# Setup phase reordered: activation-table preload, later bias-vector loads on the Activation queue, and the t_bias diagonal reduction placed later in the Vector stream

A Trainium2 kernel in raw Bass, reviewed for correctness before it was run.

## The reference

~~~python
import numpy as np
import jax
import jax.numpy as jnp
def _softmax(x, axis=-1):
    return jax.nn.softmax(x, axis=axis)
def _gelu(x):
    return jax.nn.gelu(x, approximate=True)
def _silu(x):
    return jax.nn.silu(x)
def _sigmoid(x):
    return jax.nn.sigmoid(x)
def _layernorm(x, axis=-1, eps=1e-5):
    m = jnp.mean(x, axis=axis, keepdims=True)
    v = jnp.var(x, axis=axis, keepdims=True)
    return (x - m) / jnp.sqrt(v + eps)
def _scatter_add(tgt, idx, src, axis=0):
    return tgt.at[idx].add(src)
def _segment_sum(src, seg, n):
    return jax.ops.segment_sum(src, seg, n)
kernel_name = 'mk_conv_seq_d1_conv_nchw512_364b45'
def setup_inputs(seed: int = 0):
    np.random.seed(seed)
    _w = jnp.asarray
    def _rec_inputs():
        import jax
        import jax.numpy as jnp
        _gk = jax.random.key(seed)
        x = 7.22e-05 + 1 * jax.random.normal(jax.random.fold_in(_gk, 1), (16, 512, 32, 32), jnp.float32)
        return x
    x = _rec_inputs()
    def _L0_conv_setup():
        import jax, jax.numpy as jnp
        import numpy as np
        NUM_GROUPS = 32
        EPS = 1e-06
        def group_norm(x, gamma, beta):
            B, C, H, W = x.shape
            xg = x.reshape(B, NUM_GROUPS, C // NUM_GROUPS, H, W)
            mean = jnp.mean(xg, axis=(2, 3, 4), keepdims=True)
            var = jnp.var(xg, axis=(2, 3, 4), keepdims=True)
            xn = ((xg - mean) * jax.lax.rsqrt(var + EPS)).reshape(B, C, H, W)
            return xn * gamma[None, :, None, None] + beta[None, :, None, None]
        def conv1x1(x, w, b):
            return jnp.einsum('oc,bchw->bohw', w, x) + b[None, :, None, None]
        key = jax.random.key(seed)
        ks = jax.random.split(key, 10)
        B, C, H, W = (16, 512, 32, 32)
        s = 1.0 / np.sqrt(C)
        inp = {'hidden_states': jax.random.normal(ks[0], (B, C, H, W), dtype=jnp.float32), 'norm_gamma': jnp.ones((C,), dtype=jnp.float32), 'norm_beta': jnp.zeros((C,), dtype=jnp.float32), 'wq': jax.random.normal(ks[1], (C, C), dtype=jnp.float32) * s, 'bq': jnp.zeros((C,), dtype=jnp.float32), 'wk': jax.random.normal(ks[2], (C, C), dtype=jnp.float32) * s, 'bk': jnp.zeros((C,), dtype=jnp.float32), 'wv': jax.random.normal(ks[3], (C, C), dtype=jnp.float32) * s, 'bv': jnp.zeros((C,), dtype=jnp.float32), 'wo': jax.random.normal(ks[4], (C, C), dtype=jnp.float32) * s, 'bo': jnp.zeros((C,), dtype=jnp.float32)}
        return inp
    _L0_conv_all = _L0_conv_setup()
    _L0_conv_in = {k: v for k, v in _L0_conv_all.items() if k in ('norm_gamma', 'norm_beta', 'wq', 'bq', 'wk', 'bk', 'wv', 'bv', 'wo', 'bo', )}
    del _L0_conv_all
    return {
        "x": x,
        "L0_conv_norm_gamma": _L0_conv_in["norm_gamma"],
        "L0_conv_norm_beta": _L0_conv_in["norm_beta"],
        "L0_conv_wq": _L0_conv_in["wq"],
        "L0_conv_bq": _L0_conv_in["bq"],
        "L0_conv_wk": _L0_conv_in["wk"],
        "L0_conv_bk": _L0_conv_in["bk"],
        "L0_conv_wv": _L0_conv_in["wv"],
        "L0_conv_bv": _L0_conv_in["bv"],
        "L0_conv_wo": _L0_conv_in["wo"],
        "L0_conv_bo": _L0_conv_in["bo"],
    }
def reference(x, L0_conv_norm_gamma, L0_conv_norm_beta, L0_conv_wq, L0_conv_bq, L0_conv_wk, L0_conv_bk, L0_conv_wv, L0_conv_bv, L0_conv_wo, L0_conv_bo):
    import jax
    import jax.numpy as jnp
    def _L0_conv_ref(hidden_states, norm_gamma, norm_beta, wq, bq, wk, bk, wv, bv, wo, bo):
        import jax, jax.numpy as jnp
        import numpy as np
        NUM_GROUPS = 32
        EPS = 1e-06
        def group_norm(x, gamma, beta):
            B, C, H, W = x.shape
            xg = x.reshape(B, NUM_GROUPS, C // NUM_GROUPS, H, W)
            mean = jnp.mean(xg, axis=(2, 3, 4), keepdims=True)
            var = jnp.var(xg, axis=(2, 3, 4), keepdims=True)
            xn = ((xg - mean) * jax.lax.rsqrt(var + EPS)).reshape(B, C, H, W)
            return xn * gamma[None, :, None, None] + beta[None, :, None, None]
        def conv1x1(x, w, b):
            return jnp.einsum('oc,bchw->bohw', w, x) + b[None, :, None, None]
        residual = hidden_states
        h = group_norm(hidden_states, norm_gamma, norm_beta)
        q = conv1x1(h, wq, bq)
        k = conv1x1(h, wk, bk)
        v = conv1x1(h, wv, bv)
        B, C, H, W = q.shape
        N = H * W
        qf = q.reshape(B, C, N)
        kf = k.reshape(B, C, N)
        vf = v.reshape(B, C, N)
        scale = float(C) ** (-0.5)
        attn = jnp.einsum('bci,bcj->bij', qf, kf) * scale
        attn = jax.nn.softmax(attn, axis=2)
        out = jnp.einsum('bcj,bij->bci', vf, attn).reshape(B, C, H, W)
        out = conv1x1(out, wo, bo)
        return residual + out
    def _gn(v, G=32, eps=1e-5):
        B_, C_, H_, W_ = v.shape
        g = v.reshape(B_, G, C_ // G, H_, W_)
        m = jnp.mean(g, axis=(2, 3, 4), keepdims=True)
        s = jnp.var(g, axis=(2, 3, 4), keepdims=True)
        return ((g - m) / jnp.sqrt(s + eps)).reshape(v.shape)
    def _ln_c(v, eps=1e-6):
        m = jnp.mean(v, axis=1, keepdims=True)
        s = jnp.var(v, axis=1, keepdims=True)
        return (v - m) / jnp.sqrt(s + eps)
    def _ln_t(v, eps=1e-5):
        m = jnp.mean(v, axis=-1, keepdims=True)
        s = jnp.var(v, axis=-1, keepdims=True)
        return (v - m) / jnp.sqrt(s + eps)
    def _to_tokens(v):
        B_, C_, H_, W_ = v.shape
        return v.reshape(B_, C_, H_ * W_).transpose(0, 2, 1)
    def _from_tokens(t, like):
        B_, C_, H_, W_ = like.shape
        return t.transpose(0, 2, 1).reshape(B_, C_, H_, W_)
    x = _L0_conv_ref(x, L0_conv_norm_gamma, L0_conv_norm_beta, L0_conv_wq, L0_conv_bq, L0_conv_wk, L0_conv_bk, L0_conv_wv, L0_conv_bv, L0_conv_wo, L0_conv_bo)
    return x
_drawn_inputs = setup_inputs
def setup_inputs(seed=0):
    import zlib
    import numpy as np
    out = dict(_drawn_inputs(seed))
    spreads = {'L0_conv_norm_gamma': (1.0, 0.2),
     'L0_conv_norm_beta': (0.0, 0.1),
     'L0_conv_bq': (0.0, 0.8),
     'L0_conv_bk': (0.0, 0.8),
     'L0_conv_bv': (0.0, 0.1),
     'L0_conv_bo': (0.0, 0.1)}
    factors = {}
    for name, (base, spread) in spreads.items():
        noise = np.random.default_rng([zlib.crc32(name.encode()), seed]).standard_normal(out[name].shape)
        drawn = base * np.exp(spread * noise) if base else spread * noise
        out[name] = jnp.asarray(drawn.astype(out[name].dtype))
    for name, factor in factors.items():
        out[name] = (out[name] * factor).astype(out[name].dtype)
    return out
~~~

## The kernel before

This version passed the check below.

~~~python
from contextlib import ExitStack
import concourse.bass as bass
from concourse import mybir
F32 = mybir.dt.float32
F32R = mybir.dt.float32r
ALU = mybir.AluOpType
ACT = mybir.ActivationFunctionType
MAX_ALL = bass.bass_isa.ReduceOp.max
ADD_ALL = bass.bass_isa.ReduceOp.add
P = 128
GROUPS = 32
EPS = 1e-6
def attention_program(nc, x, gamma, beta, wq, bq, wk, wv, bv, wo, bo, out):
    B, C, H, W = x.shape
    N = H * W
    KC = C // P
    NJ = N // P
    HALF = N // 2
    CG = C // GROUPS
    SCALE = float(C) ** -0.5
    PIECES = N * KC // HALF
    assert HALF == 512 and C == 512 and NJ == 2 * KC and P % CG == 0 and B % 2 == 0 and B >= 4
    x_d = x.rearrange("b (k p) h w -> b p k (h w)", p=P)
    out_d = out.rearrange("b (k p) h w -> b k p (h w)", p=P)
    w_d = {n: a.rearrange("(k p) n -> p k n", p=P) for n, a in (("q", wq), ("k", wk), ("v", wv), ("o", wo))}
    vec_d = [a.rearrange("(k p) -> p k", p=P) for a in (gamma, beta, bq, bo)]
    with ExitStack() as ctx:
        def sb(name, shape, dt=F32):
            return ctx.enter_context(nc.sbuf_tensor(name, [P, *shape], dt))
        def sem(name):
            return ctx.enter_context(nc.semaphore(name))
        wkq_hi, wkq_lo = sb("wkq_hi", [KC, C], F32R), sb("wkq_lo", [KC, C], F32R)
        wov_hi, wov_lo = sb("wov_hi", [KC, C], F32R), sb("wov_lo", [KC, C], F32R)
        h_hi, h_lo = sb("h_hi", [KC, N], F32R), sb("h_lo", [KC, N], F32R)
        t_hi, t_lo = sb("t_hi", [KC, HALF], F32R), sb("t_lo", [KC, HALF], F32R)
        v_hi, v_lo = sb("v_hi", [NJ, C], F32R), sb("v_lo", [NJ, C], F32R)
        p_hi, p_lo = sb("p_hi", [NJ, HALF], F32R), sb("p_lo", [NJ, HALF], F32R)
        xt = sb("xt", [2, KC, N])
        scores = sb("scores", [NJ, HALF])
        stage = sb("stage", [2, HALF])
        run_max, all_max = sb("run_max", [HALF]), sb("all_max", [HALF])
        run_sum, inv_sum = sb("run_sum", [HALF]), sb("inv_sum", [HALF])
        ident, group_mean = sb("ident", [P]), sb("group_mean", [P])
        vecs = sb("vecs", [4, KC])
        gamma_s, beta_s, bq_s, bo_s = (vecs[:, n, :] for n in range(4))
        t_bias, out_bias, wo_bv = sb("t_bias", [KC]), sb("out_bias", [KC]), sb("wo_bv", [KC])
        bn = sb("bn", [PIECES, 6])
        chan = sb("chan", [KC, 2])
        mean_g, diff, spread = sb("mean_g", [KC]), sb("diff", [KC]), sb("spread", [KC])
        var_g, rstd, minus_half = sb("var_g", [KC]), sb("rstd", [KC]), sb("minus_half", [KC])
        h_scale, h_shift, shift0 = sb("h_scale", [KC]), sb("h_shift", [KC]), sb("shift0", [KC])
        wq_raw, wk_raw = scores[:, 0:KC, :], scores[:, KC:2 * KC, :]
        raw = xt[:, 1, :, :].rearrange("p k n -> p (k n)")
        wv_raw = raw[:, 0:KC * C].rearrange("p (k n) -> p k n", k=KC)
        wo_raw = raw[:, KC * C:2 * KC * C].rearrange("p (k n) -> p k n", k=KC)
        wq_hi, wq_lo, wk_hi, wk_lo = v_hi[:, 0:KC, :], v_lo[:, 0:KC, :], v_hi[:, KC:NJ, :], v_lo[:, KC:NJ, :]
        wv_hi, wv_lo, wot_hi, wot_lo = p_hi[:, 0:KC, :], p_lo[:, 0:KC, :], p_hi[:, KC:NJ, :], p_lo[:, KC:NJ, :]
        bv_rows, wo_bv_terms = stage[:, 0, :], stage[:, 1, :]
        wk_bq_terms, t_bias_rows = run_max[:], all_max[:]
        bank = [ctx.enter_context(nc.psum_tensor(f"bank{n}", [P, 512], F32)) for n in range(8)]
        def t_bank(half, c):
            return bank[4 * half + c]
        def v_bank(j):
            return bank[(4 + j) % 8]
        def s_bank(half, j):
            return bank[j if half else (4 + j) % 8]
        def o_bank(half, c):
            return bank[4 * half + c]
        MEAN_BANK, VAR_BANK = bank[3], bank[4]
        wv_in, wo_in, vec_in, bv_in = (sem(n) for n in ("wv_in", "wo_in", "vec_in", "bv_in"))
        wk_in = [sem(f"wk_in{o}") for o in range(KC)]
        wq_in = [sem(f"wq_in{o}") for o in range(KC)]
        x0_in = [sem(f"x0_in{k}") for k in range(KC)]
        x_in = [sem("x_in0"), sem("x_in1")]
        out_stored = [sem("out_stored0"), sem("out_stored1")]
        consts_set, max_all, sum_all, rstd_set = (sem(n) for n in ("consts_set", "max_all", "sum_all", "rstd_set"))
        reduce_begun = sem("reduce_begun")
        wkq_summed, wov_summed, wo_turned = (sem(n) for n in ("wkq_summed", "wov_summed", "wo_turned"))
        t_summed, v_summed, s_summed, o_summed = (sem(n) for n in ("t_summed", "v_summed", "s_summed", "o_summed"))
        mean_summed, var_summed, p_used = (sem(n) for n in ("mean_summed", "var_summed", "p_used"))
        wk_high, wq_high, wv_high, wot_high, wkq_high, wov_high = (
            sem(n) for n in ("wk_high", "wq_high", "wv_high", "wot_high", "wkq_high", "wov_high"))
        t_high, v_high, h_high, p_high, s_copied, exp_set = (
            sem(n) for n in ("t_high", "v_high", "h_high", "p_high", "s_copied", "exp_set"))
        wk_split, wq_split, wv_split, wot_split, wkq_split, wov_split = (
            sem(n) for n in ("wk_split", "wq_split", "wv_split", "wot_split", "wkq_split", "wov_split"))
        bq_step, bq_summed, bv_used, diagonals_set, biases_set, t_split, v_split, h_split, p_split = (
            sem(n) for n in ("bq_step", "bq_summed", "bv_used", "diagonals_set", "biases_set", "t_split", "v_split", "h_split", "p_split"))
        max_step, centred, sum_step, inv_set = (sem(n) for n in ("max_step", "centred", "sum_step", "inv_set"))
        bn_set, chan_set, mean_step, spread_set, var_set, scale_step, h_full = (
            sem(n) for n in ("bn_set", "chan_set", "mean_step", "spread_set", "var_set", "scale_step", "h_full"))
        o_scaled, o_done = sem("o_scaled"), sem("o_done")
        block = ctx.enter_context(nc.Block())
        def images(engine, batch):
            with engine.Fori(0, B - 2, 2) as b:
                batch(b, 0, True)
                batch(b + 1, 1, True)
            batch(B - 2, 0, True)
            batch(B - 1, 1, False)
        def count(b, per_image, step):
            return b * per_image + step
        @block.sync
        def _(sp):
            for o in range(KC):
                sp.dma_start(wk_raw[:, o, :], w_d["k"][:, o, :]).then_inc(wk_in[o], 16)
                sp.dma_start(wq_raw[:, o, :], w_d["q"][:, o, :]).then_inc(wq_in[o], 16)
            sp.dma_start(wo_raw, w_d["o"]).then_inc(wo_in, 16)
            sp.dma_start(wv_raw, w_d["v"]).then_inc(wv_in, 16)
            for k in range(KC):
                sp.dma_start(xt[:, 0, k, :], x_d[0][:, k, :]).then_inc(x0_in[k], 16)
            for s in range(2):
                sp.sem_inc(out_stored[s], 16)
            def batch(b, par, more):
                if more:
                    sp.wait_ge(o_done, count(b, 8, 8))
                    sp.dma_start(xt[:, 1 - par, :, :], x_d[b + 1]).then_inc(x_in[1 - par], 16)
                for n in range(2 * KC):
                    half, c = divmod(n, KC)
                    sp.wait_ge(o_done, count(b, 8, 8 + n + 1))
                    sp.dma_start(out_d[b, c, :, half * HALF:(half + 1) * HALF],
                                 stage[:, n % 2, :]).then_inc(out_stored[n % 2], 16)
            images(sp, batch)
            for s in range(2):
                sp.wait_ge(out_stored[s], 16 * (1 + B * KC))
        @block.gpsimd
        def _(pool):
            nc.gpsimd.memset(ident[:], 0.0).then_inc(consts_set, 1)
            nc.gpsimd.memset(group_mean[:], 1.0 / CG).then_inc(consts_set, 1)
            nc.gpsimd.memset(minus_half[:], -0.5).then_inc(consts_set, 1)
            pool.wait_ge(consts_set, 3)
            nc.gpsimd.affine_select(out=ident[:], in_=ident[:], compare_op=ALU.not_equal, fill=1.0, base=0,
                                    pattern=[[-1, P]], channel_multiplier=1).then_inc(consts_set, 1)
            blocks = group_mean[:].rearrange("p (g d) -> p g d", d=CG)
            nc.gpsimd.affine_select(out=blocks, in_=blocks, compare_op=ALU.is_ge, fill=0.0, base=0,
                                    pattern=[[-CG, P // CG], [0, CG]], channel_multiplier=1).then_inc(consts_set, 1)
            pool.wait_ge(consts_set, 5)
            nc.gpsimd.affine_select(out=blocks, in_=blocks, compare_op=ALU.is_ge, fill=0.0, base=CG - 1,
                                    pattern=[[CG, P // CG], [0, CG]], channel_multiplier=-1).then_inc(consts_set, 1)
            pool.wait_ge(bq_step, KC)
            nc.gpsimd.partition_all_reduce(t_bias_rows, wk_bq_terms, P, ADD_ALL).then_inc(bq_summed, 1)
            for o in range(KC):
                pool.wait_ge(wv_high, o + 1)
                nc.gpsimd.tensor_tensor(wv_lo[:, o, :], wv_raw[:, o, :], wv_hi[:, o, :].bitcast(F32),
                                        ALU.subtract).then_inc(wv_split, 1)
            def deviation(b):
                pool.wait_ge(var_set, count(b, 1, 1))
                nc.gpsimd.tensor_tensor(rstd[:], var_g[:], minus_half[:], ALU.pow).then_inc(rstd_set, 1)
            deviation(0)
            def batch(b, par, more):
                for half in range(2):
                    pool.wait_ge(max_step, count(b, 2 * (NJ - 1), (half + 1) * (NJ - 1)))
                    pool.sem_inc(reduce_begun, 1)
                    nc.gpsimd.partition_all_reduce(all_max[:], run_max[:], P, MAX_ALL).then_inc(max_all, 1)
                    if half and more:
                        deviation(b + 1)
                    pool.wait_ge(sum_step, count(b, 2 * (NJ - 1), (half + 1) * (NJ - 1)))
                    pool.wait_ge(o_scaled, count(b, 8, 8 + half * KC))
                    pool.sem_inc(reduce_begun, 1)
                    nc.gpsimd.partition_all_reduce(inv_sum[:], run_sum[:], P, ADD_ALL).then_inc(sum_all, 1)
            images(pool, batch)
        @block.tensor
        def _(pe):
            def product(o, a_hi, a_lo, b_hi, b_lo, start, stop):
                nc.tensor.matmul(o, a_hi, b_hi, start=start, stop=False)
                nc.tensor.matmul(o, a_hi, b_lo, start=False, stop=False)
                return nc.tensor.matmul(o, a_lo, b_hi, start=False, stop=stop)
            def cols(n):
                return slice(n * P, (n + 1) * P)
            def group_means(bk, values):
                return nc.tensor.matmul(bk[:, 0:KC], group_mean[:], values, start=True, stop=True)
            for o in range(KC):
                pe.wait_ge(wk_split, o + 1)
                pe.wait_ge(wq_split, o + 1)
                for c in range(KC):
                    mm = product(bank[c][:], wq_hi[:, o, cols(c)], wq_lo[:, o, cols(c)],
                                 wk_hi[:, o, :], wk_lo[:, o, :], o == 0, o == KC - 1)
                    if o == KC - 1:
                        mm.then_inc(wkq_summed, 1)
                if o == KC - 2:
                    pe.wait_ge(wo_in, 16)
                    pe.wait_ge(consts_set, 6)
                    for n in range(KC):
                        for c in range(KC):
                            mm = nc.tensor.transpose(bank[4 + n][:, cols(c)], wo_raw[:, c, cols(n)], ident[:])
                        mm.then_inc(wo_turned, 1)
            for c in range(KC):
                pe.wait_ge(wot_split, KC)
                for o in range(KC):
                    pe.wait_ge(wv_split, o + 1)
                    mm = product(bank[4 + c][:], wv_hi[:, o, cols(c)], wv_lo[:, o, cols(c)],
                                 wot_hi[:, o, :], wot_lo[:, o, :], o == 0, o == KC - 1)
                mm.then_inc(wov_summed, 1)
                if c == 1:
                    pe.wait_ge(chan_set, KC)
                    pe.wait_ge(wkq_split, 4)
                    group_means(MEAN_BANK, chan[:, :, 0]).then_inc(mean_summed, 1)
                if c == 2:
                    pe.wait_ge(spread_set, 1)
                    group_means(bank[2], spread[:]).then_inc(var_summed, 1)
            def t_part(half, c, k):
                q = slice(half * HALF, (half + 1) * HALF)
                return product(t_bank(half, c)[:], wkq_hi[:, k, cols(c)], wkq_lo[:, k, cols(c)],
                               h_hi[:, k, q], h_lo[:, k, q], k == 0, k == KC - 1)
            def make_t_0(b):
                for k in range(KC):
                    pe.wait_ge(h_split, count(b, PIECES, 2 * (k + 1)))
                    for c in range(KC):
                        if k == 0:
                            pe.wait_ge(o_scaled, count(b, 8, c + 1))
                        mm = t_part(0, c, k)
                        if k == KC - 1:
                            mm.then_inc(t_summed, 1)
            def make_t_1(b, more):
                for c in range(KC):
                    pe.wait_ge(s_copied, count(b, 16, c + 1))
                    for k in range(KC):
                        mm = t_part(1, c, k)
                    mm.then_inc(t_summed, 1)
                    if more and c == 1:
                        pe.wait_ge(chan_set, count(b, KC, 2 * KC))
                        pe.wait_ge(s_copied, count(b, 16, NJ))
                        group_means(MEAN_BANK, chan[:, :, 0]).then_inc(mean_summed, 1)
            def make_v(b):
                for j in range(NJ):
                    if j < 4:
                        pe.wait_ge(o_scaled, count(b, 8, 4 + j + 1))
                    else:
                        pe.wait_ge(t_split, count(b, 8, j - 4 + 1))
                    for k in range(KC):
                        if j == 0:
                            pe.wait_ge(wov_split, k + 1)
                        mm = product(v_bank(j)[:], h_hi[:, k, cols(j)], h_lo[:, k, cols(j)],
                                     wov_hi[:, k, :], wov_lo[:, k, :], k == 0, k == KC - 1)
                    mm.then_inc(v_summed, 1)
            def score(half, j, k):
                return product(s_bank(half, j)[:], h_hi[:, k, cols(j)], h_lo[:, k, cols(j)],
                               t_hi[:, k, :], t_lo[:, k, :], k == 0, k == KC - 1)
            def scores_0(b):
                pe.wait_ge(t_split, count(b, 8, KC))
                for j in range(NJ):
                    pe.wait_ge(v_split, count(b, 8, j + 1))
                    for k in range(KC):
                        mm = score(0, j, k)
                    mm.then_inc(s_summed, 1)
            def scores_1(b, more):
                for k in range(KC):
                    pe.wait_ge(t_split, count(b, 8, KC + k + 1))
                    for j in range(4):
                        if k == 0:
                            pe.wait_ge(s_copied, count(b, 16, j + 4 + 1))
                            if more and s_bank(1, j) is MEAN_BANK:
                                pe.wait_ge(mean_step, count(b, 3, 3 + 1))
                        mm = score(1, j, k)
                        if k == KC - 1:
                            mm.then_inc(s_summed, 1)
                for j in range(4, NJ):
                    for k in range(KC):
                        mm = score(1, j, k)
                    mm.then_inc(s_summed, 1)
            def last_outputs(b):
                for c in range(KC):
                    pe.wait_ge(s_copied, count(b, 16, NJ + 4 + c + 1))
                    for j in range(NJ):
                        if c == 0:
                            pe.wait_ge(p_split, count(b, 16, NJ + j + 1))
                        mm = product(o_bank(1, c)[:], v_hi[:, j, cols(c)], v_lo[:, j, cols(c)],
                                     p_hi[:, j, :], p_lo[:, j, :], j == 0, j == NJ - 1)
                    mm.then_inc(o_summed, 1)
            def outputs(b, half, more):
                for j in range(NJ):
                    pe.wait_ge(p_split, count(b, 16, half * NJ + j + 1))
                    for c in range(KC):
                        if j == 0:
                            pe.wait_ge(s_copied, count(b, 16, NJ + 4 * half + c + 1))
                            if more and o_bank(half, c) is VAR_BANK:
                                pe.wait_ge(var_set, count(b, 1, 2))
                        mm = product(o_bank(half, c)[:], v_hi[:, j, cols(c)], v_lo[:, j, cols(c)],
                                     p_hi[:, j, :], p_lo[:, j, :], j == 0, j == NJ - 1)
                        if j == NJ - 1:
                            mm.then_inc(o_summed, 1)
                    if half == 0 and j < NJ - 1:
                        mm.then_inc(p_used, 1)
            def batch(b, par, more):
                make_t_0(b)
                make_v(b)
                scores_0(b)
                make_t_1(b, more)
                scores_1(b, more)
                if more:
                    pe.wait_ge(spread_set, count(b, 1, 2))
                    pe.wait_ge(s_copied, count(b, 16, NJ + 4 + 1))
                    group_means(VAR_BANK, spread[:]).then_inc(var_summed, 1)
                pe.wait_ge(v_split, count(b, 8, NJ))
                outputs(b, 0, more)
                if more:
                    outputs(b, 1, more)
                else:
                    last_outputs(b)
            images(pe, batch)
        @block.scalar
        def _(act):
            for n, a in enumerate(vec_d):
                act.dma_start(vecs[:, n, :], a, allow_slow_non_contiguous=True).then_inc(vec_in, 16)
            act.dma_start(bv_rows, bv.partition_broadcast(P)).then_inc(bv_in, 16)
            for o in range(KC):
                act.wait_ge(wk_in[o], 16)
                nc.scalar.copy(wk_hi[:, o, :], wk_raw[:, o, :]).then_inc(wk_high, 1)
                act.wait_ge(wq_in[o], 16)
                nc.scalar.copy(wq_hi[:, o, :], wq_raw[:, o, :]).then_inc(wq_high, 1)
            act.wait_ge(wv_in, 16)
            for o in range(KC):
                nc.scalar.copy(wv_hi[:, o, :], wv_raw[:, o, :]).then_inc(wv_high, 1)
            for o in range(KC):
                act.wait_ge(wo_turned, o + 1)
                nc.scalar.copy(wot_hi[:, o, :], bank[4 + o][:]).then_inc(wot_high, 1)
            for c in range(KC):
                act.wait_ge(wkq_summed, c + 1)
                nc.scalar.copy(wkq_hi[:, c, :], bank[c][:]).then_inc(wkq_high, 1)
            def high_h(b, par, k):
                act.wait_ge(scale_step, count(b, 3, 3))
                nc.scalar.activation(h_hi[:, k, :], xt[:, par, k, :], ACT.Identity, bias=h_shift[:, k:k + 1],
                                     scale=h_scale[:, k:k + 1]).then_inc(h_high, 1)
            for k in range(KC):
                high_h(0, 0, k)
            for c in range(KC):
                act.wait_ge(wov_summed, c + 1)
                nc.scalar.copy(wov_hi[:, c, :], bank[4 + c][:]).then_inc(wov_high, 1)
            def high_t(b, half, c):
                act.wait_ge(t_summed, count(b, 8, half * KC + c + 1))
                nc.scalar.activation(t_hi[:, c, :], t_bank(half, c)[:], ACT.Identity,
                                     bias=t_bias[:, c:c + 1]).then_inc(t_high, 1)
            def copy_scores(b, half, j):
                act.wait_ge(s_summed, count(b, 16, half * NJ + j + 1))
                if half == 0:
                    act.wait_ge(h_split, count(b, PIECES, j + 1))
                else:
                    act.wait_ge(sum_step, count(b, 2 * (NJ - 1), max(j, 1)))
                nc.scalar.copy(scores[:, j, :], s_bank(half, j)[:]).then_inc(s_copied, 1)
            def exponentials(b, half, j):
                act.wait_ge(centred, count(b, 16, half * NJ + j + 1))
                nc.scalar.activation(scores[:, j, :], scores[:, j, :], ACT.Exp, scale=SCALE).then_inc(exp_set, 1)
            def high_p(b, half, j):
                act.wait_ge(exp_set, count(b, 16, half * NJ + j + 1))
                if half == 1 and j < NJ - 1:
                    act.wait_ge(p_used, count(b, NJ - 1, j + 1))
                elif half == 1:
                    act.wait_ge(o_summed, count(b, 8, KC))
                nc.scalar.copy(p_hi[:, j, :], scores[:, j, :]).then_inc(p_high, 1)
            def batch(b, par, more):
                for c in range(KC):
                    high_t(b, 0, c)
                for j in range(NJ):
                    act.wait_ge(v_summed, count(b, 8, j + 1))
                    nc.scalar.copy(v_hi[:, j, :], v_bank(j)[:]).then_inc(v_high, 1)
                for j in range(NJ):
                    copy_scores(b, 0, j)
                high_t(b, 1, 0)
                exponentials(b, 0, 0)
                for j in range(NJ):
                    if 1 <= j < KC:
                        high_t(b, 1, j)
                    if j + 1 < NJ:
                        exponentials(b, 0, j + 1)
                    high_p(b, 0, j)
                for j in range(NJ):
                    copy_scores(b, 1, j)
                exponentials(b, 1, 0)
                for j in range(NJ):
                    if j + 1 < NJ:
                        exponentials(b, 1, j + 1)
                    high_p(b, 1, j)
                    if more and j < KC:
                        high_h(b + 1, 1 - par, j)
            images(act, batch)
        @block.vector
        def _(dve):
            def piece_of(par, n):
                k, half = divmod(n, 2)
                return k, xt[:, par, k, half * HALF:(half + 1) * HALF]
            def bn_piece(b, par, n):
                k, piece = piece_of(par, n)
                nc.vector.bn_stats(bn[:, n, :], piece).then_inc(bn_set, 1)
            def channel_stats(b):
                for k in range(KC):
                    nc.vector.bn_aggr(chan[:, k, :],
                                       bn[:, 2 * k:2 * k + 2, :].rearrange("p a s -> p (a s)")).then_inc(chan_set, 1)
            def group_spread(b, means=MEAN_BANK):
                dve.wait_ge(mean_summed, count(b, 1, 1))
                nc.vector.tensor_copy(mean_g[:], means[:, 0:KC]).then_inc(mean_step, 1)
                dve.wait_ge(mean_step, count(b, 3, 1))
                dve.wait_ge(chan_set, count(b, KC, KC))
                nc.vector.tensor_tensor(diff[:], chan[:, :, 0], mean_g[:], ALU.subtract).then_inc(mean_step, 1)
                dve.wait_ge(mean_step, count(b, 3, 2))
                nc.vector.tensor_tensor(diff[:], diff[:], diff[:], ALU.mult).then_inc(mean_step, 1)
                dve.wait_ge(mean_step, count(b, 3, 3))
                nc.vector.tensor_tensor(spread[:], diff[:], chan[:, :, 1], ALU.add).then_inc(spread_set, 1)
            def group_variance(b, variances=VAR_BANK):
                dve.wait_ge(var_summed, count(b, 1, 1))
                nc.vector.tensor_scalar(var_g[:], variances[:, 0:KC], EPS, None, ALU.add).then_inc(var_set, 1)
            def affine(b):
                dve.wait_ge(rstd_set, count(b, 1, 1))
                nc.vector.tensor_tensor(h_scale[:], gamma_s, rstd[:], ALU.mult).then_inc(scale_step, 1)
                dve.wait_ge(scale_step, count(b, 3, 1))
                nc.vector.tensor_tensor(shift0[:], mean_g[:], h_scale[:], ALU.mult).then_inc(scale_step, 1)
                dve.wait_ge(scale_step, count(b, 3, 2))
                nc.vector.tensor_tensor(h_shift[:], beta_s, shift0[:], ALU.subtract).then_inc(scale_step, 1)
            def low_h(b, par, n, slot):
                k, piece = piece_of(par, n)
                dve.wait_ge(scale_step, count(b, 3, 3))
                nc.vector.tensor_scalar(scores[:, slot, :], piece, h_scale[:, k:k + 1], h_shift[:, k:k + 1],
                                        ALU.mult, ALU.add).then_inc(h_full, 1)
                q = slice((n % 2) * HALF, (n % 2 + 1) * HALF)
                dve.wait_ge(h_full, count(b, PIECES, n + 1))
                dve.wait_ge(h_high, count(b, KC, k + 1))
                nc.vector.tensor_tensor(h_lo[:, k, q], scores[:, slot, :], h_hi[:, k, q].bitcast(F32),
                                        ALU.subtract).then_inc(h_split, 1)
            for o in range(KC):
                dve.wait_ge(wk_high, o + 1)
                nc.vector.tensor_tensor(wk_lo[:, o, :], wk_raw[:, o, :], wk_hi[:, o, :].bitcast(F32),
                                        ALU.subtract).then_inc(wk_split, 1)
                dve.wait_ge(wq_high, o + 1)
                nc.vector.tensor_tensor(wq_lo[:, o, :], wq_raw[:, o, :], wq_hi[:, o, :].bitcast(F32),
                                        ALU.subtract).then_inc(wq_split, 1)
            dve.wait_ge(vec_in, 16 * len(vec_d))
            nc.vector.tensor_scalar(wk_bq_terms, wk_raw[:, 0, :], bq_s[:, 0:1], None, ALU.mult).then_inc(bq_step, 1)
            for o in range(1, KC):
                dve.wait_ge(bq_step, o)
                nc.vector.scalar_tensor_tensor(wk_bq_terms, wk_raw[:, o, :], bq_s[:, o:o + 1], wk_bq_terms,
                                               ALU.mult, ALU.add).then_inc(bq_step, 1)
            dve.wait_ge(bq_summed, 1)
            dve.wait_ge(consts_set, 6)
            for c in range(KC):
                if c:
                    dve.wait_ge(diagonals_set, c)
                nc.vector.tensor_tensor_reduce(out=wk_bq_terms[:, 0:P], in0=t_bias_rows[:, c * P:(c + 1) * P],
                                               in1=ident[:], scale=1.0, scalar=0.0, op0=ALU.mult, op1=ALU.add,
                                               accum_out=t_bias[:, c:c + 1]).then_inc(diagonals_set, 1)
            for n in range(PIECES):
                dve.wait_ge(x0_in[n // 2], 16)
                bn_piece(0, 0, n)
                if n == 1:
                    for o in range(KC):
                        dve.wait_ge(wot_high, o + 1)
                        nc.vector.tensor_tensor(wot_lo[:, o, :], bank[4 + o][:], wot_hi[:, o, :].bitcast(F32),
                                                ALU.subtract).then_inc(wot_split, 1)
            dve.wait_ge(bn_set, PIECES)
            channel_stats(0)
            for c in range(KC):
                dve.wait_ge(wkq_high, c + 1)
                nc.vector.tensor_tensor(wkq_lo[:, c, :], bank[c][:], wkq_hi[:, c, :].bitcast(F32),
                                        ALU.subtract).then_inc(wkq_split, 1)
            group_spread(0)
            group_variance(0, bank[2])
            affine(0)
            dve.wait_ge(var_set, 1)
            dve.sem_inc(o_scaled, 4)
            for n in range(PIECES):
                low_h(0, 0, n, n)
            for c in range(KC):
                dve.wait_ge(wov_high, c + 1)
                nc.vector.tensor_tensor(wov_lo[:, c, :], bank[4 + c][:], wov_hi[:, c, :].bitcast(F32),
                                        ALU.subtract).then_inc(wov_split, 1)
            dve.wait_ge(wov_split, KC)
            dve.sem_inc(o_scaled, 4)
            dve.wait_ge(bv_in, 16)
            for c in range(KC):
                if c:
                    dve.wait_ge(bv_used, c)
                nc.vector.tensor_tensor_reduce(out=wo_bv_terms, in0=wo_raw[:, c, :], in1=bv_rows, scale=1.0,
                                               scalar=0.0, op0=ALU.mult, op1=ALU.add,
                                               accum_out=wo_bv[:, c:c + 1]).then_inc(bv_used, 1)
            dve.wait_ge(bv_used, KC)
            nc.vector.tensor_tensor(out_bias[:], wo_bv[:], bo_s, ALU.add).then_inc(biases_set, 1)
            dve.wait_ge(biases_set, 1)
            dve.sem_inc(o_done, 8)
            def low_t(b, half, c):
                dve.wait_ge(t_high, count(b, 8, half * KC + c + 1))
                nc.vector.scalar_tensor_tensor(t_lo[:, c, :], t_bank(half, c)[:], t_bias[:, c:c + 1],
                                               t_hi[:, c, :].bitcast(F32), ALU.add, ALU.subtract).then_inc(t_split, 1)
            def maximum(b, half, j):
                dve.wait_ge(s_copied, count(b, 16, half * NJ + j + 1))
                if j >= 2:
                    dve.wait_ge(max_step, count(b, 2 * (NJ - 1), half * (NJ - 1) + j - 1))
                before = scores[:, 0, :] if j == 1 else run_max[:]
                nc.vector.tensor_tensor(run_max[:], before, scores[:, j, :], ALU.max).then_inc(max_step, 1)
            def centre(b, half, j):
                dve.wait_ge(max_all, count(b, 2, half + 1))
                nc.vector.tensor_tensor(scores[:, j, :], scores[:, j, :], all_max[:], ALU.subtract).then_inc(centred, 1)
            def low_p(b, half, j):
                dve.wait_ge(p_high, count(b, 16, half * NJ + j + 1))
                nc.vector.tensor_tensor(p_lo[:, j, :], scores[:, j, :], p_hi[:, j, :].bitcast(F32),
                                        ALU.subtract).then_inc(p_split, 1)
            def add_up(b, half, j):
                if j >= 2:
                    dve.wait_ge(sum_step, count(b, 2 * (NJ - 1), half * (NJ - 1) + j - 1))
                before = scores[:, 0, :] if j == 1 else run_sum[:]
                nc.vector.tensor_tensor(run_sum[:], before, scores[:, j, :], ALU.add).then_inc(sum_step, 1)
            def inverse(b, half):
                dve.wait_ge(sum_all, count(b, 2, half + 1))
                nc.vector.reciprocal(inv_sum[:], inv_sum[:]).then_inc(inv_set, 1)
            def scale_out(b, n):
                half, c = divmod(n, KC)
                dve.wait_ge(o_summed, count(b, 8, n + 1))
                dve.wait_ge(out_stored[n % 2], count(b, 16 * KC, 16 * (n // 2 + 1)))
                dve.wait_ge(inv_set, count(b, 2, half + 1))
                nc.vector.tensor_tensor(stage[:, n % 2, :], o_bank(half, c)[:], inv_sum[:],
                                        ALU.mult).then_inc(o_scaled, 1)
            def add_residual(b, par, n):
                half, c = divmod(n, KC)
                dve.wait_ge(o_scaled, count(b, 8, 8 + n + 1))
                nc.vector.scalar_tensor_tensor(stage[:, n % 2, :], xt[:, par, c, half * HALF:(half + 1) * HALF],
                                               out_bias[:, c:c + 1], stage[:, n % 2, :], ALU.add,
                                               ALU.add).then_inc(o_done, 1)
            def next_h(b, par, n):
                dve.wait_ge(sum_step, count(b, 2 * (NJ - 1), NJ - 1 + max(n, 1)))
                low_h(b + 1, 1 - par, n, n)
            def outputs(b, par, half):
                for n in range(half * KC, (half + 1) * KC, 2):
                    scale_out(b, n)
                    scale_out(b, n + 1)
                    add_residual(b, par, n)
                    add_residual(b, par, n + 1)
            def batch(b, par, more):
                for c in range(KC):
                    low_t(b, 0, c)
                for j in range(NJ):
                    dve.wait_ge(v_high, count(b, 8, j + 1))
                    nc.vector.tensor_tensor(v_lo[:, j, :], v_bank(j)[:], v_hi[:, j, :].bitcast(F32),
                                            ALU.subtract).then_inc(v_split, 1)
                if more:
                    dve.wait_ge(x_in[1 - par], count(b, 8, 16 - 8 * par))
                for j in range(NJ):
                    if more:
                        bn_piece(b + 1, 1 - par, j)
                    if j >= 1:
                        if more and j == NJ - 1:
                            dve.wait_ge(bn_set, count(b, PIECES, 2 * PIECES))
                        maximum(b, 0, j)
                if more:
                    channel_stats(b + 1)
                centre(b, 0, 0)
                centre(b, 0, 1)
                for j in range(NJ):
                    if 1 <= j <= KC:
                        low_t(b, 1, j - 1)
                    if j == 2 and more:
                        group_spread(b + 1)
                    if j + 2 < NJ:
                        centre(b, 0, j + 2)
                    low_p(b, 0, j)
                    if j >= 1:
                        add_up(b, 0, j)
                inverse(b, 0)
                for j in range(1, NJ):
                    maximum(b, 1, j)
                if more:
                    group_variance(b + 1)
                centre(b, 1, 0)
                centre(b, 1, 1)
                if more:
                    affine(b + 1)
                for j in range(NJ):
                    if j + 2 < NJ:
                        centre(b, 1, j + 2)
                    low_p(b, 1, j)
                    if j >= 1:
                        add_up(b, 1, j)
                    if more and j >= 2:
                        next_h(b, par, j - 2)
                if more:
                    next_h(b, par, NJ - 2)
                    next_h(b, par, NJ - 1)
                outputs(b, par, 0)
                inverse(b, 1)
                if more:
                    outputs(b, par, 1)
                else:
                    for n in range(KC, 2 * KC):
                        scale_out(b, n)
                        add_residual(b, par, n)
            images(dve, batch)
_TAKEN = {"x": "x", "L0_conv_norm_gamma": "gamma", "L0_conv_norm_beta": "beta", "L0_conv_wq": "wq",
          "L0_conv_bq": "bq", "L0_conv_wk": "wk", "L0_conv_wv": "wv", "L0_conv_bv": "bv",
          "L0_conv_wo": "wo", "L0_conv_bo": "bo"}
def kernel(**inputs):
    import numpy as np
    import concourse.bacc as bacc
    from concourse.bass_utils import run_bass_kernel_spmd
    nc = bacc.Bacc("TRN2", target_bir_lowering=False, num_devices=1)
    arrays, args = {}, {}
    for name, short in _TAKEN.items():
        a = np.ascontiguousarray(inputs[name])
        arrays[f"in_{short}"] = a
        args[short] = nc.dram_tensor(f"in_{short}", a.shape, mybir.dt.from_np(a.dtype), kind="ExternalInput").ap()
    shape = arrays["in_x"].shape
    args["out"] = nc.dram_tensor("out", shape, F32, kind="ExternalOutput").ap()
    attention_program(nc, **args)
    r = run_bass_kernel_spmd(nc, [arrays], core_ids=[0])
    return r.results[0]["out"]
~~~

## The change

The change shortens the prologue before the first image. The Exp table is loaded while the weights are still arriving. The small gamma/beta/bq/bo/bv loads are issued only after two chunks of wk and wq have been rounded. The four diagonal reductions that produce `t_bias` move behind the first image's normalisation and the `wov_lo` split, so the Vector engine no longer stops for the Pool all-reduce before it starts `bn_stats`.

~~~diff
--- before.py
+++ after.py
@@ -298,16 +298,18 @@
                     last_outputs(b)
             images(pe, batch)
         @block.scalar
         def _(act):
-            for n, a in enumerate(vec_d):
-                act.dma_start(vecs[:, n, :], a, allow_slow_non_contiguous=True).then_inc(vec_in, 16)
-            act.dma_start(bv_rows, bv.partition_broadcast(P)).then_inc(bv_in, 16)
+            nc.scalar.preload_act_table(ACT.Exp)
             for o in range(KC):
                 act.wait_ge(wk_in[o], 16)
                 nc.scalar.copy(wk_hi[:, o, :], wk_raw[:, o, :]).then_inc(wk_high, 1)
                 act.wait_ge(wq_in[o], 16)
                 nc.scalar.copy(wq_hi[:, o, :], wq_raw[:, o, :]).then_inc(wq_high, 1)
+                if o == 1:
+                    for n, a in enumerate(vec_d):
+                        act.dma_start(vecs[:, n, :], a, allow_slow_non_contiguous=True).then_inc(vec_in, 16)
+                    act.dma_start(bv_rows, bv.partition_broadcast(P)).then_inc(bv_in, 16)
             act.wait_ge(wv_in, 16)
             for o in range(KC):
                 nc.scalar.copy(wv_hi[:, o, :], wv_raw[:, o, :]).then_inc(wv_high, 1)
             for o in range(KC):
@@ -426,16 +428,8 @@
             for o in range(1, KC):
                 dve.wait_ge(bq_step, o)
                 nc.vector.scalar_tensor_tensor(wk_bq_terms, wk_raw[:, o, :], bq_s[:, o:o + 1], wk_bq_terms,
                                                ALU.mult, ALU.add).then_inc(bq_step, 1)
-            dve.wait_ge(bq_summed, 1)
-            dve.wait_ge(consts_set, 6)
-            for c in range(KC):
-                if c:
-                    dve.wait_ge(diagonals_set, c)
-                nc.vector.tensor_tensor_reduce(out=wk_bq_terms[:, 0:P], in0=t_bias_rows[:, c * P:(c + 1) * P],
-                                               in1=ident[:], scale=1.0, scalar=0.0, op0=ALU.mult, op1=ALU.add,
-                                               accum_out=t_bias[:, c:c + 1]).then_inc(diagonals_set, 1)
             for n in range(PIECES):
                 dve.wait_ge(x0_in[n // 2], 16)
                 bn_piece(0, 0, n)
                 if n == 1:
@@ -459,8 +453,16 @@
             for c in range(KC):
                 dve.wait_ge(wov_high, c + 1)
                 nc.vector.tensor_tensor(wov_lo[:, c, :], bank[4 + c][:], wov_hi[:, c, :].bitcast(F32),
                                         ALU.subtract).then_inc(wov_split, 1)
+            dve.wait_ge(bq_summed, 1)
+            dve.wait_ge(consts_set, 6)
+            for c in range(KC):
+                if c:
+                    dve.wait_ge(diagonals_set, c)
+                nc.vector.tensor_tensor_reduce(out=wk_bq_terms[:, 0:P], in0=t_bias_rows[:, c * P:(c + 1) * P],
+                                               in1=ident[:], scale=1.0, scalar=0.0, op0=ALU.mult, op1=ALU.add,
+                                               accum_out=t_bias[:, c:c + 1]).then_inc(diagonals_set, 1)
             dve.wait_ge(wov_split, KC)
             dve.sem_inc(o_scaled, 4)
             dve.wait_ge(bv_in, 16)
             for c in range(KC):
~~~

## The check

The check is the build for the chip, then a run in the instruction-level simulator with its race detector on. The run must end, and the outputs must be finite and agree with the reference within bounds. The ways it can end:

A. it passes
B. a data race: two accesses to the same memory (SBUF, PSUM or DRAM) that nothing orders, a PSUM bank conflict among them
C. a semaphore race: a wait that different increments can meet, or an increment or clear that is not ordered with a wait and can change what the wait sees
D. deadlock or hang: instructions wait on each other for ever, whether the build finds the cycle, the simulator stops, or the run times out
E. NaN or inf turns up in an output or on the way
F. wrong values: finite, but they differ from the reference by more than the check allows
G. a read of memory that was never written or still holds another tile's data, or an access out of bounds
H. the build refuses the kernel: no space, an operand or instruction that the hardware rules do not allow, or a check of the builder such as low-precision accumulation
I. the chip stops the program with an error

## The review, before the run

**Least trusted place: `t_bias`, Vector to Activation.** The four `tensor_tensor_reduce` instructions write it through `accum_out=t_bias[:, c:c + 1]`. Activation reads it in `high_t` as `bias=t_bias[:, c:c + 1]`, and the only wait there is `act.wait_ge(t_summed, count(b, 8, half * KC + c + 1))`. `diagonals_set` is waited on only by Vector itself, up to 3. Any ordering must therefore come through another semaphore that Activation waits on, such as `t_summed` from PE.

Before the change the reductions preceded `bn_stats`, `wkq_split` and every `h_split` in Vector's stream. PE's wait on `h_split` then carried the order to `t_summed`.

After the change, Vector's order is:
- `sem_inc(o_scaled, 4)`
- eight `low_h` (`h_split` reaches 8)
- four `wov_lo`
- the four diagonals
- the second `sem_inc(o_scaled, 4)`

For image 0, `make_t_0` waits on `h_split` at 2, 4, 6 and 8, and on `o_scaled` at 1 to 4. The first `sem_inc` alone satisfies the latter. Every one of these values is reached before the first diagonal issues, so `t_summed` can reach 4 with `t_bias` unwritten.

Activation's preceding work gives no help. Its `wov_hi` copies wait on `wov_summed`, and `wov_high` orders Activation before Vector, which is the wrong direction. The second `o_scaled` increment does follow the diagonals, but it gates `make_v` (5 to 8) and not `make_t_0(0)`. Activation issues all four `high_t(0, 0, c)` before its first `v_summed` wait.

**Timing of that pair.** After `h_split` reaches 8, Vector still has four 512-wide PSUM subtractions, roughly 0.65 µs each, before the first diagonal. PE needs only the k=3, c=0 product (three matmuls) to raise `t_summed` to 1, plus whatever backlog it carries. The two land within about a microsecond of each other. If the read comes first, the bias is unwritten NaN. If the write comes first, the values are right, yet nothing orders the pair. A race detector objects in both cases.

**Checked and safe:**
- `all_max` as `t_bias_rows`: Pool's next write waits on `max_step` 7, which Vector raises after the diagonals.
- `run_max` as `wk_bq_terms`: Pool's read ends before `bq_summed`, and Vector waits on that before overwriting `[:, 0:P]`. `maximum` comes later on the same engine, after further self-waits.
- `wk_raw` in `scores[:, 4:8]`: `low_h` overwrites it. Vector's `bq_step` reads come before `dve.wait_ge(bn_set, PIECES)`, and Pool also passes its `bq_step` wait before `rstd_set`. Activation's reads are ordered by `wk_high`.
- `low_t` reading `t_bias` on Vector: the later `bv_used` and `biases_set` self-waits come after the diagonals.
- `vec_in`: four loads give 64 and Vector waits for `16 * len(vec_d)`. Activation reaches the loads after `wk_in[1]` and `wq_in[1]`, which come from SP alone, so there is no cycle.
- `bv_in`: one load, one wait at 16. `stage[:, 0, :]` has no other writer until `scale_out`.
- `bq_summed`: Pool needs `bq_step` 4, which Vector raises before the moved code. Pool then goes on to `wv_lo` and `deviation(0)`, and no wait depends on the diagonals.
- `o_scaled` still totals 8 in the prologue, and all per-image counts are unchanged.
- PSUM: the moved reductions touch SBUF only, so bank ownership is unchanged.
- Table preload: it touches no tensor. The Trainium skill's "ScalarE: Activation LUTs" page says copy and identity sit in every table set, so they run under the Exp set. A builder objection to the call is only a residual chance.
- Numerics and shapes are the same instructions as before.

Later images are safe for `t_bias`, since `make_t_0(b)` then waits on increments made well after the diagonals. The fault is confined to the first half of image 0, and the repair is a wait on `diagonals_set` in the Activation stream before `high_t`.

Chances: A 3%, B 81%, C 1%, D 1%, E 6%, F 1%, G 4%, H 3%, I 0%.

Forecast: B.

## The result

The version read memory that it had not written, or went out of bounds.

~~~text
RuntimeError: Attempt to read data for sbuf tensor t_bias (id: 28) accessed memory that's uninitialized
~~~

## The repair

A later version passed the same check. Against the failing version:

~~~diff
--- before.py
+++ after.py
@@ -327,6 +327,7 @@
             for c in range(KC):
                 act.wait_ge(wov_summed, c + 1)
                 nc.scalar.copy(wov_hi[:, c, :], bank[4 + c][:]).then_inc(wov_high, 1)
+            act.wait_ge(diagonals_set, KC)
             def high_t(b, half, c):
                 act.wait_ge(t_summed, count(b, 8, half * KC + c + 1))
                 nc.scalar.activation(t_hi[:, c, :], t_bank(half, c)[:], ACT.Identity,
@@ -462,6 +463,7 @@
                 nc.vector.tensor_tensor_reduce(out=wk_bq_terms[:, 0:P], in0=t_bias_rows[:, c * P:(c + 1) * P],
                                                in1=ident[:], scale=1.0, scalar=0.0, op0=ALU.mult, op1=ALU.add,
                                                accum_out=t_bias[:, c:c + 1]).then_inc(diagonals_set, 1)
+            dve.wait_ge(diagonals_set, KC)
             dve.wait_ge(wov_split, KC)
             dve.sem_inc(o_scaled, 4)
             dve.wait_ge(bv_in, 16)
~~~

## Which parts matter

Each of these was run through the same check:

- only the part of the repair at lines 330 to 330 (from `def high_t(b, half, c):`) of the failing version: passed the check
- only the part of the repair at lines 465 to 465 (from `dve.wait_ge(wov_split, KC)`) of the failing version: read memory that it had not written, or went out of bounds, as before

## Why

**The fault.** Activation reads `t_bias` in `high_t` as `bias=t_bias[:, c:c + 1]`. The only wait there is `act.wait_ge(t_summed, count(b, 8, half * KC + c + 1))`, which for image 0 and half 0 asks PE for 1 to 4. Vector writes `t_bias` once, through the four `tensor_tensor_reduce` instructions with `accum_out=t_bias[:, c:c + 1]`. No Activation wait in the failing version names `diagonals_set`.

Before the change, those reductions stood ahead of `bn_piece`, `wkq_split` and every `low_h` in Vector's stream. PE's wait on `h_split` in `make_t_0` therefore followed them, and `t_summed` passed that order on to Activation.

The change put the reductions after the eight `low_h` and the four `wov_lo` subtractions. `make_t_0(0)` needs `h_split` at 2, 4, 6 and 8 and `o_scaled` at 1 to 4. Vector has raised all of these before it issues the first reduction. Activation's own work before `high_t`, the `wov_hi` copies, depends on `wov_summed` and not on Vector's reductions.

**How the message comes about.** After the last `h_split`, Vector still has four 512-wide subtractions from PSUM to run before the first reduction. PE needs only the last product for `c == 0`, plus any backlog, before it raises `t_summed` to 1, and Activation may then read column 0. In the simulated run a read of `t_bias` came before its write, and the tool reported that the access was uninitialised.

The wait `dve.wait_ge(bq_summed, 1)` is unlikely to be what delayed Vector. Pool issues that all-reduce ahead of its `wv_lo` work and `deviation(0)`, and Vector has already waited for both by way of `wov_high` and `rstd_set`.

**The repair.** `act.wait_ge(diagonals_set, KC)`, placed after the `wov_hi` copies, is the cure, and alone it passed the check. Vector raises `diagonals_set` four times, so reaching `KC` means that all four columns are complete. `t_bias` is never written again, so one wait covers every image. It makes no cycle, because the reductions need only `wov_high`, `bq_summed`, `consts_set` and earlier Vector work, and Activation raises `wov_high` before it waits. The wait adds the missing producer-to-consumer order, so it does more than silence the check.

It also orders Vector's own read in `low_t`. That read waits on `t_high`, which Activation now raises only after the reductions.

The second line, `dve.wait_ge(diagonals_set, KC)` in the Vector stream, does not remove the fault; alone it failed as before. It holds back Vector and the second `dve.sem_inc(o_scaled, 4)`, which gates `make_v`. Neither `make_t_0(0)` nor `high_t(0, 0, c)` waits for that.

The table preload and the later bias-vector loads were unchanged in the passing run, so neither is in itself a fault that the check reports.

**Not settled.** The message names the tensor but neither the engine nor the column. The part runs point to Activation. Column 0 is the first it reads in program order, but no run shows which column was refused.

## On a chip

It can do harm: the Trainium skill's "Trainium Architecture — The Big Picture" says that engines run in parallel and synchronise only through semaphores, so `high_t` could take whatever bytes `t_bias` held. By the code, `low_t` forms `t_lo` from the bank plus `t_bias` minus `t_hi`, so a correct later read there would make up part of a wrong finite bias, but `product` leaves out the low-by-low term and a NaN would not be repaired. Which order a chip would give, and how large the error would be, is not shown.

## The review in hindsight

The review named the cause and proposed the wait in the Activation stream that passed on its own, but it chose B and gave G 4%. The step that went wrong is "A race detector objects in both cases."

It took for granted that the race report would come first. `t_bias` has no writer before the four reductions, so a read that arrives early touches never-written bytes before there is any conflicting write to pair it with. The review itself said that the bias would then be unwritten, yet gave that outcome little weight.

Its own figures leaned that way. Four subtractions at roughly 0.65 µs come to about 2.6 µs of Vector work before the first reduction, set against three matmuls and a backlog on PE, neither of which it priced. Without the backlog the sum does not settle the order, but it gave no ground for treating the early read, and with it G, as unlikely.

## What to carry to other kernels

When a producer moves later in its engine's stream, list every reader on other engines and find the wait that reaches the producer's new place. A semaphore that covered it only through earlier program order can stop doing so without any line of the reader changing. If the buffer is written only once, also ask which side arrives first: in the run above the early read was reported as uninitialised memory. See that the reader's stream waits for the producer, directly or through another engine; here a wait added only in the writer's stream left the failure as it was.
